# A change to a kernel

A Trainium2 kernel in Tile. Each change is traced through the code before it is run; then its result is given, and at the end why.

## The inputs

From the reference program:

~~~python
kernel_name = 'mk_sandwich_d1_jaxref_r8_b0f2b5'
~~~

The reference program's inputs, by name, type and shape:

~~~text
L0_attn_x: float32 [8, 256, 256]
L0_attn_Wq: float32 [256, 256]
L0_attn_Wk: float32 [256, 64]
L0_attn_Wv: float32 [256, 64]
L0_attn_Wo: float32 [256, 256]
L0_attn_b_out: float32 [256]
L0_ffn_w_router: float32 [8, 256]
L0_ffn_wg: float32 [8, 640, 256]
L0_ffn_wu: float32 [8, 640, 256]
L0_ffn_wd: float32 [8, 256, 640]
L0_ffn_sg: float32 [2, 640, 256]
L0_ffn_su: float32 [2, 640, 256]
L0_ffn_sd: float32 [2, 256, 640]
~~~

## The kernel

This version passes the check below. Parts that the changes do not touch are left out, as marked.

~~~python
from contextlib import ExitStack
import concourse.bass as bass
import concourse.tile as tile
from concourse import mybir
from concourse.bass import ts
from concourse.masks import make_identity
from concourse._compat import with_exitstack
F32 = mybir.dt.float32
F32R = mybir.dt.float32r
BF16 = mybir.dt.bfloat16
I32 = mybir.dt.int32
AF = mybir.ActivationFunctionType
ALU = mybir.AluOpType
AX = mybir.AxisListType
PSUM = bass.MemoryType.PSUM
P = 128
EPS = 1e-5
NEG = -1e30
HD = 8
HB = 32
SHIFT = 96
EB = 256
@with_exitstack
def attn_moe_kernel(
    ctx: ExitStack,
    tc: tile.TileContext,
    x: bass.AP,
    wq: bass.AP,
    wk: bass.AP,
    wv: bass.AP,
    wo: bass.AP,
    b_out: bass.AP,
    wr: bass.AP,
    shared: bass.AP,
    routed: bass.AP,
    rope: bass.AP,
    out: bass.AP,
):
    nc = tc.nc
    B, T, D = x.shape
    KC = D // P
    TT = T // P
    NT = B * TT
    NH = D // HD
    NSEL = routed.shape[0] // P
    WR = routed.shape[1]
    I = WR // 3 // KC
    IC = I // P
    WS = shared.shape[1]
    IS = WS // 3 // KC
    ISC = IS // P
    G = 4
    NKV = NH // G
    NK = NKV * HD
    NC = NKV // G
    J = 3
    NS = -(-NKV // J)
    KR = SHIFT + 2 * J
    QSCALE = HD**-0.5
    FT = 4
    NTOK = NT * P
    ET = EB // P
    RW = 4
    NBLK = (2 * NTOK - NSEL) // EB + NSEL
    const = ctx.enter_context(tc.tile_pool(name="const", bufs=1))
    keep = ctx.enter_context(tc.tile_pool(name="keep", bufs=1))
    dram = ctx.enter_context(
        tc.tile_pool(name="dram", bufs=1, space=bass.MemoryType.DRAM)
    )
    small = ctx.enter_context(tc.tile_pool(name="small", bufs=4))
    shared_pool = ctx.enter_context(tc.tile_pool(name="shared", bufs=1))
    ps_mm = ctx.enter_context(tc.tile_pool(name="ps_mm", bufs=5, space=PSUM))
    ps_tp = ctx.enter_context(tc.tile_pool(name="ps_tp", bufs=2, space=PSUM))
    ps_av = ctx.enter_context(tc.tile_pool(name="ps_av", bufs=1, space=PSUM))
    early = ExitStack()
    aconst = early.enter_context(tc.tile_pool(name="aconst", bufs=1))
    work = early.enter_context(tc.tile_pool(name="work", bufs=2))
    xs = keep.tile([P, NT, D], F32, name="xs")
    records = keep.tile([P, NT, 2, RW], I32, name="records")
    rows = dram.tile([NTOK, D], F32, name="rows")
    slots = dram.tile([NSEL * NTOK, RW], I32, name="slots")
    results = dram.tile([2 * NTOK + P, D], F32, name="results")
    shared_out = dram.tile([NTOK, D], F32, name="shared_out")
    ident = const.tile([P, P], F32, name="ident")
    make_identity(nc, ident)
    def load_x(b):
        nc.sync.dma_start(
            out=xs[:, ts(b, TT), :], in_=x[b].rearrange("(t p) d -> p t d", p=P)
        )
    load_x(0)
    wqkv = aconst.tile([P, KC, D + 2 * NK], F32, name="wqkv")
    for w, lo, n in ((wq, 0, D), (wk, D, NK), (wv, D + NK, NK)):
        nc.scalar.dma_start(
            out=wqkv[:, :, lo : lo + n], in_=w.rearrange("(k p) n -> p k n", p=P)
        )
    ropes = aconst.tile([P, 2, TT, HD], F32, name="ropes")
# ... lines 97 to 99 left out
    wo_sb = aconst.tile([P, KC, D], F32, name="wo_sb")
    nc.scalar.dma_start(out=wo_sb, in_=wo.rearrange("(k p) n -> p k n", p=P))
    bias = aconst.tile([P, D], F32, name="bias")
    nc.scalar.dma_start(out=bias, in_=b_out.partition_broadcast(P))
    wr_sb = const.tile([P, KC, NSEL], F32, name="wr_sb")
    nc.scalar.dma_start(out=wr_sb, in_=wr)
    mask = aconst.tile([P, P], BF16, name="mask")
    nc.gpsimd.memset(mask, 0.0)
    nc.gpsimd.affine_select(
        out=mask,
        in_=mask,
        pattern=[[-1, P]],
        compare_op=ALU.is_ge,
        fill=NEG,
        base=0,
        channel_multiplier=1,
    )
    ident_b = aconst.tile([P, P], BF16, name="ident_b")
    nc.vector.tensor_copy(ident_b, ident)
    ident_r = aconst.tile([P, P], F32R, name="ident_r")
    nc.vector.tensor_copy(ident_r, ident)
    order = const.tile([P, NSEL], F32, name="order")
    for e in range(NSEL):
        nc.gpsimd.memset(order[:, e : e + 1], float(NSEL - e))
    ones = const.tile([P, P], BF16, name="ones")
    before = const.tile([P, P], BF16, name="before")
    nc.gpsimd.memset(ones, 1.0)
    nc.gpsimd.affine_select(
        out=before,
        in_=ones,
        pattern=[[1, P]],
        compare_op=ALU.is_gt,
        fill=0.0,
        base=0,
        channel_multiplier=-1,
    )
    upto = const.tile([P, NSEL, NSEL], F32, name="upto")
    nc.gpsimd.memset(upto, 1.0)
    nc.gpsimd.affine_select(
        out=upto,
        in_=upto,
        pattern=[[1, NSEL], [-1, NSEL]],
        compare_op=ALU.is_ge,
        fill=0.0,
        base=0,
        channel_multiplier=0,
    )
    def counter(name, n, step, by_partition=0):
        i = const.tile([P, n], I32, name=f"{name}_i")
        nc.gpsimd.iota(i, pattern=[[step, n]], base=0, channel_multiplier=by_partition)
        f = const.tile([P, n], F32, name=name)
        nc.vector.tensor_copy(f, i)
        return f
    region0 = counter("region0", NSEL, NTOK)
    fills = counter("fills", NTOK // EB, EB)
    blocks = counter("blocks", NBLK, 1)
    cum = const.tile([P, NT + 1, NSEL], BF16, name="cum")
    nc.vector.memset(cum[:, 0, :], 0.0)
    place1 = aconst.tile([P, J, 1], F32, name="place1")
    nc.gpsimd.memset(place1[SHIFT:P], 1.0)
    for sign, base in ((1, 0), (-1, 1)):
        nc.gpsimd.affine_select(
            out=place1[SHIFT:P],
            in_=place1[SHIFT:P],
            pattern=[[-2 * sign, J], [0, 1]],
            compare_op=ALU.is_ge,
            fill=0.0,
            base=base,
            channel_multiplier=sign,
        )
    qAs, ksts, v_aug = [], [], []
    for i in range(3):
        t = aconst.tile([P, NS * G, T], F32R, name=f"qA_{i}")
        nc.vector.memset(t[:, (NS - 1) * G :, :].bitcast(F32), 0.0)
        qAs.append(t)
        t = aconst.tile([P, NKV, T], F32R, name=f"kst_{i}")
        nc.vector.memset(t[0:SHIFT].bitcast(F32), 0.0)
        for k0 in range(0, NKV, J):
            n = min(J, NKV - k0)
            nc.scalar.copy(
                t[SHIFT:P, k0 : k0 + n, :], place1[SHIFT:P, 0:n, :].to_broadcast([P - SHIFT, n, T])
            )
        ksts.append(t)
    for i in range(3 * TT):
        t = aconst.tile([P, NKV, 32], F32, name=f"v_aug{i}")
# ... lines 185 to 187 left out
    half = const.tile([P, FT], F32, name="half")
    nc.gpsimd.memset(half, -0.5)
    ws_sb = const.tile([P, WS], F32, name="ws_sb")
    per = NSEL * NTOK // P
    unused = aconst.tile([P, per, RW], I32, name="unused")
    nc.gpsimd.memset(unused, 0)
    nc.gpsimd.iota(
        unused[:, :, 1], pattern=[[0, per]], base=2 * NTOK, channel_multiplier=1
    )
    nc.gpsimd.memset(records, 0)
    nc.gpsimd.iota(
        records[:, :, :, 0], pattern=[[P, NT], [0, 2]], base=0, channel_multiplier=1
    )
    nc.gpsimd.iota(
        records[:, :, :, 1], pattern=[[2, NT], [1, 2]], base=0, channel_multiplier=2 * NT
    )
    def moments(mv, i, src):
        st = small.tile([P, 6], F32, tag="st", name="st")
        nc.vector.bn_stats(st, src)
        nc.vector.bn_aggr(mv[:, i, :], st)
    def rstd(mv, n):
        r = small.tile([P, n], F32, tag=f"rstd{n}", name="r")
        nc.gpsimd.tensor_scalar(r, mv[:, :, 1], EPS, None, ALU.add)
        nc.gpsimd.tensor_tensor(r, r, half[:, 0:n], ALU.pow)
        return r
    def normed(dst, src, mv, r, i):
        nc.vector.tensor_scalar(
            dst, src, mv[:, i, 0:1], r[:, i : i + 1], ALU.subtract, ALU.mult
        )
    timeline = []
    def at(when, step, *args):
        timeline.append((when, len(timeline), step, args))
    held = {}
    def clear_slots():
        nc.scalar.dma_start(out=slots.rearrange("(p r) c -> p r c", p=P), in_=unused)
    def load_shared():
        nc.scalar.dma_start(out=ws_sb, in_=shared)
    def norm1(b):
        mv = small.tile([P, TT, 2], F32, tag="mv1", name=f"mv1_{b}", bufs=2)
        for tt in range(TT):
            moments(mv, tt, xs[:, b * TT + tt, :])
        r = rstd(mv, TT)
        for tt in range(TT):
            xn = work.tile([P, D], F32, tag="xn", name=f"xn{b}_{tt}")
            normed(xn, xs[:, b * TT + tt, :], mv, r, tt)
            held["xn", b, tt] = xn
    def transposed(b, tt):
        xn = held.pop(("xn", b, tt))
        pt = ps_tp.tile([P, KC, P], F32, tag="tp", name=f"pxn{b}_{tt}")
        for k in range(KC):
            nc.tensor.transpose(pt[:, k, :], xn[:, ts(k, P)], ident)
        xnT = work.tile([P, KC, P], F32, tag="xnT", name=f"xnT{b}_{tt}", bufs=1)
        nc.scalar.copy(xnT, pt)
        held["xnT", b, tt] = xnT
    NHK = (D + NK) // HD
    H2 = HD // 2
    def project(b, tt):
        xnT = held.pop(("xnT", b, tt))
        pq = ps_tp.tile([P, D + 2 * NK], F32, tag="tp", name=f"pq{b}_{tt}")
        for k in range(KC):
# ... lines 248 to 259 left out
        ra = work.tile([P, NHK, HD], F32, tag="ra", name=f"ra{b}_{tt}", bufs=1)
        rb = work.tile([P, NHK, HD], F32, tag="rb", name=f"rb{b}_{tt}", bufs=1)
        cos, sin = ropes[:, 0, tt, :], ropes[:, 1, tt, :]
        nc.vector.tensor_tensor(
            ra, heads, cos.unsqueeze(1).to_broadcast([P, NHK, HD]), ALU.mult
        )
        for to, of in ((0, H2), (H2, 0)):
            nc.vector.tensor_tensor(
                rb[:, :, to : to + H2],
                heads[:, :, of : of + H2],
                sin[:, to : to + H2].unsqueeze(1).to_broadcast([P, NHK, H2]),
                ALU.mult,
            )
        full = work.tile([P, NHK, HD], F32, tag="full", name=f"full{b}_{tt}")
        nc.gpsimd.tensor_tensor(full, ra, rb, ALU.add)
        qs = work.tile([P, NS * G, J * HB], F32R, tag="qs", name=f"qs{b}_{tt}", bufs=1)
        ks = work.tile([P, NKV * HB], F32R, tag="ks", name=f"ks{b}_{tt}")
        held["qs", b, tt] = full, qs, ks
    def split(b, tt, i):
        full, qs, ks = held["qs", b, tt]
        if i == 0:
            to = ks.rearrange("p (h b a d) -> p h b a d", b=2, a=2, d=HD)
            of = full[:, NH:, :].unsqueeze(2).to_broadcast([P, NKV, 2, HD])
            pairs = [(to[:, :, :, 0, :], to[:, :, :, 1, :], of)]
        else:
            c, b2 = divmod(i - 1, 2)
            n = heads_in(c)
            to = qs[:, ts(c, G), 0 : n * HB].rearrange(
                "p g (j a b d) -> p j g a b d", a=2, b=2, d=HD
            )
            of = full[:, c * J * G : (c * J + n) * G, :].rearrange(
                "p (j g) d -> p j g d", g=G
            )
            pairs = [(to[:, :, :, 0, b2, :], to[:, :, :, 1, b2, :], of)]
        for low, high, of in pairs:
            nc.gpsimd.tensor_copy(high, of)
            nc.gpsimd.tensor_tensor(low, of, high, ALU.subtract)
    def heads_in(c):
        return min(J, NKV - c * J)
    def keysT(b, tt):
        ks = held["qs", b, tt][2]
        if tt == 0:
            held["kA", b] = work.tile(
# ... lines 303 to 305 left out
        pt = ps_tp.tile([P, NS, P], F32, tag="tp", name=f"pkT{b}_{tt}")
# ... lines 307 to 315 left out
        whole = NKV // J
# ... lines 317 to 319 left out
    def keys_apart(b):
        kA, kst = held.pop(("kA", b)), ksts[b % 3]
        for j in range(J):
            n = len(range(j, NKV, J))
            part = slice(HB * j, HB * j + HB)
            nc.sync.dma_start(
                out=kst[part, j:NKV:J, :].bitcast(F32), in_=kA[part, 0:n, :].bitcast(F32)
            )
    def queriesT(b, tt, c):
        qs = held["qs", b, tt][1]
        n = heads_in(c) * HB
        pt = ps_tp.tile([P, G, P], F32, tag="tp", name=f"pqT{b}_{tt}_{c}")
# ... lines 332 to 340 left out
    def maxima_of(b, tt):
        width = (tt + 1) * P
        for c in range(NS):
            per = min(512 // width, heads_in(c))
            for k0 in range(0, heads_in(c), per):
                nk = min(per, heads_in(c) - k0)
                ng = 512 // (nk * width)
                for g0 in range(0, G, ng):
                    yield c, c * J + k0, nk, g0, ng
    def maxima(b, tt, c, k0, nk, g0, ng):
        qA, kst = qAs[b % 3], ksts[b % 3]
        if ("nmx", b, tt) not in held:
            held["nmx", b, tt] = small.tile(
# ... lines 354 to 357 left out
        sc = ps_mm.tile([P, ng, nk, width], F32, tag="mm", name="sc")
# ... lines 359 to 380 left out
    def split_shift(b, tt):
        nmx = held.pop(("nmx", b, tt))
        nhl = small.tile([P, NKV, 2, G], F32R, tag="nhl", name=f"nhl{b}_{tt}", bufs=2)
        nc.vector.tensor_copy(nhl[:, :, 1, :], nmx)
        nc.vector.tensor_tensor(nhl[:, :, 0, :], nmx, nhl[:, :, 1, :], ALU.subtract)
        held["nhl", b, tt] = nhl
    def shiftT(b, tt):
        nhl = held.pop(("nhl", b, tt))
        pm = ps_tp.tile([2 * NH, P], F32, tag="tp", name=f"pm{b}_{tt}")
# ... lines 390 to 396 left out
        nm = work.tile([2 * NH, P], F32R, tag="nm", name=f"nm{b}_{tt}")
# ... lines 398 to 405 left out
    def weights_of(b, kv, s, t):
        sc = ps_mm.tile([P, G, P], F32, tag="mm", name="scT")
# ... lines 408 to 414 left out
        e = work.tile([P, G, P], F32, tag="ex", name="ex", bufs=EX)
        nc.scalar.activation(e, sc, AF.Exp, scale=QSCALE)
# ... lines 417 to 427 left out
    def values(b, c, s, t):
        if s == 0:
            held["av", b, c, t] = ps_av.tile([P, 512], F32, tag="av", name=f"av{b}_{c}_{t}")
# ... lines 431 to 440 left out
        if s == t:
            avs = work.tile([P, 512], F32, tag="avs", name="avs")
            nc.vector.tensor_copy(avs, held.pop(("av", b, c, t)))
            held["avs", b, c, t] = avs
    def softmaxed(b, c, t):
        avs = held.pop(("avs", b, c, t))
        if c == 0:
            held["cx", b, t] = work.tile([P, D], F32, tag="cx", name=f"cx{b}_{t}", bufs=4)
        cx = held["cx", b, t]
        pt = ps_tp.tile([P, G, G, 32], F32, tag="tp", name="pav")
# ... lines 451 to 454 left out
        rs = small.tile([P, G, G], F32, tag="rs", name="rs")
# ... lines 456 to 464 left out
    def contextT(b, t):
        cx = held.pop(("cx", b, t))
        pt = ps_tp.tile([P, KC, P], F32, tag="tp", name=f"pcx{b}_{t}")
        for k in range(KC):
            nc.tensor.transpose(pt[:, k, :], cx[:, ts(k, P)], ident)
        cxT = work.tile([P, KC, P], F32, tag="cxT", name=f"cxT{b}_{t}")
        nc.scalar.copy(cxT, pt)
        held["cxT", b, t] = cxT
    def projected(b, t):
        cxT = held.pop(("cxT", b, t))
        py = ps_tp.tile([P, D], F32, tag="tp", name=f"py{b}_{t}")
# ... lines 476 to 483 left out
        if t == 0:
            held["y", b] = (
                work.tile([P, TT, D], F32, tag="y", name=f"y{b}", bufs=1),
                small.tile([P, TT, 2], F32, tag="mvy", name=f"mvy{b}", bufs=2),
# ... lines 488 to 491 left out
    def norm_y(g):
        y, mvy = held["y", g]
        r = rstd(mvy, TT)
        for i in range(TT):
            normed(y[:, i, :], y[:, i, :], mvy, r, i)
    def residual(g, i):
        y, n = held["y", g][0], g * TT + i
        nc.gpsimd.tensor_tensor(xs[:, n, :], xs[:, n, :], y[:, i, :], ALU.add)
    def norm2(g):
        del held["y", g]
        mv2 = small.tile([P, TT, 2], F32, tag="mv2", name=f"mv2_{g}", bufs=2)
# ... lines 503 to 505 left out
        xn = shared_pool.tile([P, TT, D], F32, tag="x2n", name=f"x2n{g}")
# ... lines 507 to 512 left out
    def tokensT(g, i):
        if i == 0:
            held["x2T", g] = shared_pool.tile(
                [P, KC, T], F32, tag="x2T", name=f"x2T{g}", bufs=3
            )
        pt = ps_tp.tile([P, KC, P], F32, tag="tp", name=f"px2{g}_{i}")
        for k in range(KC):
            nc.tensor.transpose(pt[:, k, :], held["x2n", g][:, i, ts(k, P)], ident)
        nc.scalar.copy(held["x2T", g][:, :, ts(i, P)], pt)
    def sel(name, n=NSEL):
        return small.tile([P, TT, n] if n else [P, TT], F32, tag=name, name=name, bufs=2)
    def wide(a):
        return a.unsqueeze(2).to_broadcast([P, TT, NSEL])
    def logits(g):
        pl = ps_tp.tile([P, TT, NSEL], F32, tag="tp", name=f"pl{g}")
# ... lines 528 to 537 left out
        nc.scalar.activation(s, pl, AF.Exp, scale=-1.0)
        held["s", g] = s
    def best(s, k):
        m, eq, pr, hot = sel(f"m{k}", 0), sel("eq"), sel("pr", 0), sel(f"hot{k}")
        nc.vector.tensor_reduce(m, s, AX.X, ALU.max)
        nc.vector.tensor_tensor(eq, s, wide(m), ALU.is_equal)
        nc.vector.tensor_tensor(
            eq, eq, order.unsqueeze(1).to_broadcast([P, TT, NSEL]), ALU.mult
        )
        nc.vector.tensor_reduce(pr, eq, AX.X, ALU.max)
        nc.vector.tensor_tensor(hot, eq, wide(pr), ALU.is_equal)
        return m, hot
    def choose(g):
        s = held.pop(("s", g))
        nc.vector.tensor_scalar_add(s, s, 1.0)
        nc.vector.reciprocal(s, s)
        m1, hot1 = best(s, 1)
        nc.vector.scalar_tensor_tensor(s, hot1, -2.0, s, ALU.mult, ALU.add)
        m2, hot2 = best(s, 2)
        chosen = small.tile([P, TT, NSEL], BF16, tag="chosen", name="chosen", bufs=2)
        nc.vector.tensor_tensor(chosen, hot1, hot2, ALU.add)
        for i in range(TT):
            n = g * TT + i
            nc.vector.tensor_tensor(
                cum[:, n + 1, :], cum[:, n, :], chosen[:, i, :], ALU.add
            )
        held["hot", g] = hot1, hot2, chosen
        den = sel("den", 0)
        nc.vector.tensor_tensor(den, m1, m2, ALU.add)
        nc.vector.reciprocal(den, den)
        for k, m in enumerate((m1, m2)):
            weight = sel(f"weight{k}", 0)
            nc.vector.tensor_tensor(weight, m, den, ALU.mult)
            held["weight", g, k] = weight
    def places(g):
        hot1, hot2, chosen = held.pop(("hot", g))
        place = ps_tp.tile([P, TT, NSEL], F32, tag="tp", name=f"place{g}")
        for i in range(TT):
# ... lines 576 to 583 left out
        nc.vector.tensor_tensor(
            row, place, region0.unsqueeze(1).to_broadcast([P, TT, NSEL]), ALU.add
        )
        for k, hot in enumerate((hot1, hot2)):
            to_row = sel("to_row")
            nc.vector.tensor_tensor(to_row, hot, row, ALU.mult)
            to = small.tile([P, TT], I32, tag=f"to{k}", name=f"to{k}", bufs=2)
            row_of = sel("row_of", 0)
            nc.vector.tensor_reduce(row_of, to_row, AX.X, ALU.add)
            nc.vector.tensor_copy(to, row_of)
            held["to", g, k] = to
    def scatter(g, i):
        n = g * TT + i
        for k in range(2):
# ... lines 598 to 600 left out
            )
            put = nc.gpsimd.indirect_dma_start(
                out=slots,
                out_offset=bass.IndirectOffsetOnAxis(
                    ap=held["to", g, k][:, i : i + 1], axis=0
                ),
                in_=record,
                in_offset=None,
            )
            tc.declare_no_dep(put.ins, group="slots", reason="slots differ")
            tc.add_to_no_dep_group("slots", put.ins)
    def parts(w, ic):
        n = ic * P * KC
        gate, up = (
            w[:, lo : lo + n].rearrange("p (k i) -> p k i", k=KC) for lo in (0, n)
        )
        return gate, up, w[:, 2 * n :].rearrange("p (i d) -> p i d", d=D)
    def gate_up(w, ic, i, xT):
        gate, up, _ = parts(w, ic)
        gu = ps_mm.tile([P, 2, EB], F32, tag="mm", name="gu")
        for half, m in enumerate((gate, up)):
            for k in range(KC):
                nc.tensor.matmul(
                    gu[:, half, :],
                    lhsT=m[:, k, ts(i, P)],
                    rhs=xT[:, k, :],
                    start=(k == 0),
                    stop=(k == KC - 1),
                )
        return gu
    def down(w, ic, act, t):
        po = ps_mm.tile([P, D], F32, tag="mm", name="po")
        d = parts(w, ic)[2]
        for k in range(ic):
            nc.tensor.matmul(
                po,
                lhsT=act[:, k, ts(t, P)],
                rhs=d[:, k, :],
                start=(k == 0),
                stop=(k == ic - 1),
            )
        return po
    def shared_gate_up(b, i):
        if i == 0:
            held["act", b] = shared_pool.tile([P, ISC, T], F32, tag="sact", name=f"sact{b}")
        x2T = held["x2T", b]
        gu = gate_up(ws_sb, ISC, i, x2T)
        th = shared_pool.tile([P, T], F32, tag="th", name="th", bufs=2)
        nc.scalar.activation(th, gu[:, 0, :], AF.Tanh, scale=0.5)
        nc.vector.scalar_tensor_tensor(th, th, 1.0, gu[:, 0, :], ALU.add, ALU.mult)
        nc.vector.scalar_tensor_tensor(
            held["act", b][:, i, :], th, 0.5, gu[:, 1, :], ALU.mult, ALU.mult
        )
    def shared_down(b, t):
        po = down(ws_sb, ISC, held["act", b], t)
        if b == B - 1:
            nc.vector.tensor_copy(acc[:, b * TT + t, :], po)
            return
        ya = shared_pool.tile([P, D], F32, tag="ya", name=f"ya{b}_{t}", bufs=2)
        nc.vector.tensor_copy(ya, po)
        by_tile = shared_out.rearrange("(p n) d -> p n d", n=NT)
        nc.sync.dma_start(out=by_tile[:, b * TT + t, :], in_=ya)
    def shared_back():
        n = (B - 1) * TT
        nc.scalar.dma_start(
            out=acc[:, 0:n, :],
            in_=shared_out.rearrange("(p n) d -> p n d", n=NT)[:, 0:n, :],
        )
    def block_table():
        pc = ps_tp.tile([P, NSEL], F32, tag="tp", name="pc")
        nc.tensor.matmul(pc, lhsT=ones, rhs=cum[:, NT, :], start=True, stop=True)
        FB = NTOK // EB
        more = const.tile([P, NSEL, FB], F32, name="more")
        nc.vector.tensor_tensor(
            more,
            pc.unsqueeze(2).to_broadcast([P, NSEL, FB]),
            fills.unsqueeze(1).to_broadcast([P, NSEL, FB]),
            ALU.is_gt,
        )
        nb = const.tile([P, NSEL], F32, name="nb")
        nc.vector.tensor_reduce(nb, more, AX.X, ALU.add)
        nbs = nb.unsqueeze(1).to_broadcast([P, NSEL, NSEL])
        run = const.tile([P, NSEL, NSEL], F32, name="run")
        nc.vector.tensor_tensor(run, upto, nbs, ALU.mult)
        end = const.tile([P, NSEL], F32, name="end")
        nc.vector.tensor_reduce(end, run, AX.X, ALU.add)
        final = const.tile([P, 1], F32, name="final")
        nc.vector.tensor_scalar_add(final, end[:, NSEL - 1 : NSEL], -1.0)
        block = const.tile([P, NBLK], F32, name="block")
        nc.vector.tensor_scalar(block, blocks, final, None, ALU.min)
        shape = [P, NBLK, NSEL]
        def by_expert(a):
            return a.unsqueeze(1).to_broadcast(shape)
        def by_block(a):
            return a.unsqueeze(2).to_broadcast(shape)
        def summed(name, a):
            t = const.tile([P, NBLK], F32, name=name)
            nc.vector.tensor_reduce(t, a, AX.X, ALU.add)
            return t
        past = const.tile(shape, F32, name="past")
        nc.vector.tensor_tensor(past, by_expert(end), by_block(block), ALU.is_le)
        expert = summed("expert", past)
        which = const.tile([P, NBLK], I32, name="which")
        nc.vector.tensor_copy(which, expert)
        nc.vector.tensor_tensor(past, past, by_expert(nb), ALU.mult)
        start = summed("start", past)
        nc.vector.tensor_tensor(start, block, start, ALU.subtract)
        nc.vector.tensor_scalar_mul(start, start, float(EB))
        first = const.tile([P, NBLK], I32, name="first")
        nc.vector.scalar_tensor_tensor(
            first, expert, float(NTOK), start, ALU.mult, ALU.add
        )
        return which, first
    def gathered(dst, src, idx):
        nc.gpsimd.indirect_dma_start(
            out=dst,
            out_offset=None,
            in_=src,
            in_offset=bass.IndirectOffsetOnAxis(ap=idx, axis=0),
        )
    def number(engine, a, b, most):
        return engine.value_load(a[0:1, b : b + 1], min_val=0, max_val=most)
    def fetch_weights(b):
        held["w", b] = wpool.tile([P, 1, WR], F32, tag="w", name=f"w{b}")
        e = number(nc.sync, which, b, NSEL - 1)
        nc.sync.dma_start(
            out=held["w", b],
            in_=routed.rearrange("(e p) w -> p e w", p=P)[:, bass.ds(e, 1), :],
        )
    def fetch_records(b):
        held["of", b] = ffn.tile([P, ET, RW], I32, tag="of", name=f"of{b}", bufs=6)
        s = number(nc.gpsimd, first, b, NSEL * NTOK - EB)
        nc.gpsimd.dma_start(
            out=held["of", b],
            in_=slots[bass.ds(s, EB), :].rearrange("(p t) c -> p t c", t=ET),
        )
    def fetch_rows(b):
        held["xg", b] = [
            ffn.tile([P, D], F32, tag="xg", name=f"xg{b}_{t}", bufs=4 * ET)
            for t in range(ET)
        ]
        for t in range(ET):
            gathered(held["xg", b][t], rows, held["of", b][:, t, 0:1])
    def block_gate_up(w, xg, b):
        pt = ps_tp.tile([P, KC, EB], F32, tag="tp", name=f"pxg{b}")
        for t in range(ET):
            for k in range(KC):
                nc.tensor.transpose(pt[:, k, ts(t, P)], xg[t][:, ts(k, P)], ident)
        xgT = ffn.tile([P, KC, EB], F32, tag="xgT", name=f"xgT{b}")
        nc.scalar.copy(xgT, pt)
        act = ffn.tile([P, IC, EB], F32, tag="act", name=f"act{b}")
        for i in range(IC):
            gu = gate_up(w, IC, i, xgT)
            sg = ffn.tile([P, EB], F32, tag="sg", name="sg", bufs=3)
            nc.scalar.activation(sg, gu[:, 0, :], AF.Silu)
            nc.vector.tensor_tensor(act[:, i, :], sg, gu[:, 1, :], ALU.mult)
        return act
    def block_down(w, b, act):
        of = held.pop(("of", b))
        for t in range(ET):
            po = down(w, IC, act, t)
            y = ffn.tile([P, D], F32, tag="yb", name=f"yb{b}_{t}", bufs=4)
            nc.vector.tensor_scalar(y, po, of[:, t, 2:3].bitcast(F32), None, ALU.mult)
            nc.gpsimd.indirect_dma_start(
                out=results,
                out_offset=bass.IndirectOffsetOnAxis(ap=of[:, t, 1:2], axis=0),
                in_=y,
                in_offset=None,
            )
    def fetch_results(g):
        held["ye", g] = ffn.tile([P, FT, 2, D], F32, tag="ye", name=f"ye{g}", bufs=4)
        nc.sync.dma_start(
            out=held["ye", g],
            in_=results[0 : 2 * NTOK, :].rearrange("(p n k) d -> p n k d", n=NT, k=2)[
                :, ts(g, FT), :, :
            ],
        )
    def finish(g, tiles):
        some = slice(tiles[0], tiles[-1] + 1)
        y0, y1 = (held["ye", g][:, some, k, :] for k in range(2))
        lo, n = g * FT + tiles[0], len(tiles)
        a = acc[:, lo : lo + n, :]
        nc.gpsimd.tensor_tensor(y0, y0, y1, ALU.add)
        nc.vector.tensor_tensor(a, a, y0, ALU.add)
        mv3 = small.tile([P, n, 2], F32, tag="mv3", name=f"mv3_{g}", bufs=2)
        for j in range(n):
            moments(mv3, j, a[:, j, :])
        r = rstd(mv3, n)
        mr = small.tile([P, n], F32, tag="mr", name="mr", bufs=2)
        nc.vector.scalar_tensor_tensor(mr, mv3[:, :, 0], -1.0, r, ALU.mult, ALU.mult)
        for j in range(n):
            nc.scalar.activation(
                a[:, j, :], a[:, j, :], AF.Identity, scale=r[:, j : j + 1], bias=mr[:, j : j + 1]
            )
        nc.vector.tensor_tensor(a, a, xs[:, lo : lo + n, :], ALU.add)
        nc.sync.dma_start(
            out=out.rearrange("b (t p) d -> p (b t) d", p=P)[:, lo : lo + n, :], in_=a
        )
    EX = 9
    at(-0.9, clear_slots)
    at(-0.5, load_shared)
    for b in range(B):
# ... lines 803 to 822 left out
        for c in range(NC):
            for t in range(TT):
# ... lines 825 to 830 left out
                if c == NC - 1:
                    at(when + 0.15, contextT, b, t)
                    at(when + 0.19, projected, b, t)
        last = b == B - 1
        a = b + (1.175 if last else 1.22)
        at(a, norm_y, b)
        for t in range(TT):
            at(a + 0.02 + 0.01 * t, residual, b, t)
        at(a + 0.07, norm2, b)
        for t in range(TT):
            at(a + 0.12 + 0.02 * t, tokensT, b, t)
        at(a + 0.16, logits, b)
        at(a + 0.2, choose, b)
        at(a + 0.26, places, b)
        for t in range(TT):
            at(a + 0.28 + 0.03 * t, scatter, b, t)
    spans = {b: (b + 1.45, b + 2.45) for b in range(B - 4)}
    spans[B - 4] = B - 2.55, B - 1.4
    spans[B - 3] = B - 1.4, B - 0.1
    spans[B - 2] = B, B + 0.8
    for b, (a, z) in spans.items():
        step = (z - a) / (ISC + 2 * TT)
        for i in range(ISC):
            at(a + step * i, shared_gate_up, b, i)
        for t in range(TT):
            at(a + step * (ISC + 2 * t), shared_down, b, t)
    def free_early():
        nonlocal acc, wpool, ffn
        early.close()
        late = ctx.enter_context(tc.tile_pool(name="late", bufs=1))
        acc = late.tile([P, NT, D], F32, name="acc")
        wpool = ctx.enter_context(tc.tile_pool(name="wpool", bufs=3))
        ffn = ctx.enter_context(tc.tile_pool(name="ffn", bufs=2))
    def make_table():
        nonlocal which, first
        which, first = block_table()
    acc = wpool = ffn = which = first = None
    AHEAD = 2
    at(B + 0.26, free_early)
    at(B + 0.44, make_table)
    at(B + 0.5, fetch_weights, 0)
    at(B + 0.51, fetch_weights, 1)
    for b in range(AHEAD + 1):
        at(B + 0.56 + 0.01 * b, fetch_records, b)
    for b in range(AHEAD):
        at(B + 0.6 + 0.01 * b, fetch_rows, b)
    with tc.manual_schedule():
        for _, _, step, args in sorted(timeline, key=lambda e: e[:2]):
            step(*args)
    pending = None
    for b in range(NBLK):
        if b + AHEAD + 1 < NBLK:
            fetch_records(b + AHEAD + 1)
        if b + AHEAD < NBLK:
            fetch_weights(b + AHEAD)
            fetch_rows(b + AHEAD)
        w = held.pop(("w", b))[:, 0, :]
        act = block_gate_up(w, held["xg", b], b)
        if pending is not None:
            block_down(*pending)
        pending = (w, b, act)
        if b == NBLK // 2:
            shared_back()
    block_down(*pending)
    for i in range(ISC):
        shared_gate_up(B - 1, i)
    for t in range(TT):
        shared_down(B - 1, t)
    NF = NT // FT
    for g in range(NF - 1):
        fetch_results(g)
        finish(g, range(FT))
    fetch_results(NF - 1)
    finish(NF - 1, range(FT - TT))
    finish(NF - 1, range(FT - TT, FT))
def _rope_constants(np, T, dim, theta=10000.0):
    f = np.float32
    inv = (f(1.0) / np.power(f(theta), np.arange(0, dim, 2, dtype=f) / f(dim))).astype(f)
    freqs = np.outer(np.arange(T, dtype=f), inv).astype(f)
    cos, sin = np.cos(freqs), np.sin(freqs)
    both = np.stack([np.concatenate([cos, cos], 1), np.concatenate([-sin, sin], 1)])
    return np.ascontiguousarray(
        both.reshape(2, T // 128, 128, dim).transpose(2, 0, 1, 3).astype(f)
    )
def kernel(**inputs):
# ... lines 916 to 918 left out
    def given(name):
        return np.asarray(inputs["L0_" + name])
    def rows_inner(w):
        u, o, i = w.shape
        return np.ascontiguousarray(w.reshape(u, o, i // 128, 128).transpose(0, 3, 2, 1))
    x = given("attn_x")
    D = x.shape[2]
    arrays = {"x": x}
    for name in ("Wq", "Wk", "Wv", "Wo", "b_out"):
        arrays[name] = given("attn_" + name)
    arrays["w_router"] = rows_inner(given("ffn_w_router")[None])[0]
    def laid_out(w):
        return rows_inner(w).transpose(1, 0, 2, 3).reshape(128, w.shape[0], -1)
    sg, su, sd = (given("ffn_" + name) for name in ("sg", "su", "sd"))
    one = [w.reshape(1, -1, D) for w in (sg, su)] + [sd.transpose(1, 0, 2).reshape(1, D, -1)]
    arrays["shared"] = np.concatenate([laid_out(w)[:, 0] for w in one], 1)
    three = [laid_out(given("ffn_" + name)) for name in ("wg", "wu", "wd")]
    arrays["routed"] = np.concatenate(three, 2).transpose(1, 0, 2).reshape(-1, three[0].shape[2] * 3)
    arrays["rope"] = _rope_constants(np, x.shape[1], HD)
    nc = bacc.Bacc("TRN2", target_bir_lowering=False, num_devices=1)
    fed, args = {}, []
    for name, a in arrays.items():
        a = np.ascontiguousarray(a)
        fed[f"in_{name}"] = a
        args.append(
            nc.dram_tensor(
                f"in_{name}", a.shape, mybir.dt.from_np(a.dtype), kind="ExternalInput"
            ).ap()
        )
    args.append(nc.dram_tensor("out_0", x.shape, F32, kind="ExternalOutput").ap())
    with tile.TileContext(nc) as tc:
        attn_moe_kernel(tc, *args)
    return run(nc, [fed], core_ids=[0]).results[0]["out_0"]
~~~

## The check

Each version is built for the chip and then run in the instruction-level simulator with its race detector on. The run must end, and the outputs must be finite and agree with the reference within bounds. A version can fail by a data race, a semaphore race, a deadlock, NaN or inf, wrong values, a read of memory that it has not written, or a refusal by the build. The simulator fills memory that was never written with NaN and refuses most reads of bytes that still belong to an earlier tile. Tile gives a tile its slot at its first write; tiles of one tag take their slots in the order in which the code first writes them, while other ready work may be reordered; a deadlock over slots is found when the kernel is built.

## Change 1, to the kernel above

~~~diff
--- before.py
+++ after.py
@@ -152,7 +152,7 @@
         return f
     region0 = counter("region0", NSEL, NTOK)
     fills = counter("fills", NTOK // EB, EB)
-    blocks = counter("blocks", NBLK, 1)
+    blocks = counter("blocks", NBLK - NSEL, 1)
     cum = const.tile([P, NT + 1, NSEL], BF16, name="cum")
     nc.vector.memset(cum[:, 0, :], 0.0)
     place1 = aconst.tile([P, J, 1], F32, name="place1")
@@ -645,6 +645,11 @@
             held["act", b] = shared_pool.tile([P, ISC, T], F32, tag="sact", name=f"sact{b}")
         x2T = held["x2T", b]
         gu = gate_up(ws_sb, ISC, i, x2T)
+        if b == B - 1:
+            sg = shared_pool.tile([P, T], F32, tag="th", name="sg", bufs=2)
+            nc.scalar.activation(sg, gu[:, 0, :], AF.Silu)
+            nc.vector.tensor_tensor(held["act", b][:, i, :], sg, gu[:, 1, :], ALU.mult)
+            return
         th = shared_pool.tile([P, T], F32, tag="th", name="th", bufs=2)
         nc.scalar.activation(th, gu[:, 0, :], AF.Tanh, scale=0.5)
         nc.vector.scalar_tensor_tensor(th, th, 1.0, gu[:, 0, :], ALU.add, ALU.mult)
@@ -654,7 +659,9 @@
     def shared_down(b, t):
         po = down(ws_sb, ISC, held["act", b], t)
         if b == B - 1:
-            nc.vector.tensor_copy(acc[:, b * TT + t, :], po)
+            j = (b * TT + t) % FT
+            y = held["ye", b * TT // FT][:, j, 0, :]
+            nc.vector.tensor_tensor(acc[:, b * TT + t, :], po, y, ALU.add)
             return
         ya = shared_pool.tile([P, D], F32, tag="ya", name=f"ya{b}_{t}", bufs=2)
         nc.vector.tensor_copy(ya, po)
@@ -669,12 +676,12 @@
     def block_table():
         pc = ps_tp.tile([P, NSEL], F32, tag="tp", name="pc")
         nc.tensor.matmul(pc, lhsT=ones, rhs=cum[:, NT, :], start=True, stop=True)
-        FB = NTOK // EB
+        FB = NTOK // EB - 1
         more = const.tile([P, NSEL, FB], F32, name="more")
         nc.vector.tensor_tensor(
             more,
             pc.unsqueeze(2).to_broadcast([P, NSEL, FB]),
-            fills.unsqueeze(1).to_broadcast([P, NSEL, FB]),
+            fills[:, 1:].unsqueeze(1).to_broadcast([P, NSEL, FB]),
             ALU.is_gt,
         )
         nb = const.tile([P, NSEL], F32, name="nb")
@@ -686,27 +693,27 @@
         nc.vector.tensor_reduce(end, run, AX.X, ALU.add)
         final = const.tile([P, 1], F32, name="final")
         nc.vector.tensor_scalar_add(final, end[:, NSEL - 1 : NSEL], -1.0)
-        block = const.tile([P, NBLK], F32, name="block")
+        block = const.tile([P, NBLK - NSEL], F32, name="block")
         nc.vector.tensor_scalar(block, blocks, final, None, ALU.min)
-        shape = [P, NBLK, NSEL]
+        shape = [P, NBLK - NSEL, NSEL]
         def by_expert(a):
             return a.unsqueeze(1).to_broadcast(shape)
         def by_block(a):
             return a.unsqueeze(2).to_broadcast(shape)
         def summed(name, a):
-            t = const.tile([P, NBLK], F32, name=name)
+            t = const.tile([P, NBLK - NSEL], F32, name=name)
             nc.vector.tensor_reduce(t, a, AX.X, ALU.add)
             return t
         past = const.tile(shape, F32, name="past")
         nc.vector.tensor_tensor(past, by_expert(end), by_block(block), ALU.is_le)
         expert = summed("expert", past)
-        which = const.tile([P, NBLK], I32, name="which")
+        which = const.tile([P, NBLK - NSEL], I32, name="which")
         nc.vector.tensor_copy(which, expert)
         nc.vector.tensor_tensor(past, past, by_expert(nb), ALU.mult)
         start = summed("start", past)
         nc.vector.tensor_tensor(start, block, start, ALU.subtract)
-        nc.vector.tensor_scalar_mul(start, start, float(EB))
-        first = const.tile([P, NBLK], I32, name="first")
+        nc.vector.tensor_scalar(start, start, 1.0, float(EB), ALU.add, ALU.mult)
+        first = const.tile([P, NBLK - NSEL], I32, name="first")
         nc.vector.scalar_tensor_tensor(
             first, expert, float(NTOK), start, ALU.mult, ALU.add
         )
@@ -721,19 +728,25 @@
     def number(engine, a, b, most):
         return engine.value_load(a[0:1, b : b + 1], min_val=0, max_val=most)
     def fetch_weights(b):
-        held["w", b] = wpool.tile([P, 1, WR], F32, tag="w", name=f"w{b}")
-        e = number(nc.sync, which, b, NSEL - 1)
+        w = held["w", b] = wpool.tile([P, WR], F32, tag="w", name=f"w{b}")
+        if b < NSEL:
+            nc.sync.dma_start(out=w, in_=routed[ts(b, P), :])
+            return
+        e = number(nc.sync, which, b - NSEL, NSEL - 1)
         nc.sync.dma_start(
-            out=held["w", b],
+            out=w.unsqueeze(1),
             in_=routed.rearrange("(e p) w -> p e w", p=P)[:, bass.ds(e, 1), :],
         )
     def fetch_records(b):
         held["of", b] = ffn.tile([P, ET, RW], I32, tag="of", name=f"of{b}", bufs=6)
-        s = number(nc.gpsimd, first, b, NSEL * NTOK - EB)
-        nc.gpsimd.dma_start(
-            out=held["of", b],
-            in_=slots[bass.ds(s, EB), :].rearrange("(p t) c -> p t c", t=ET),
-        )
+        if b < NSEL:
+            engine = nc.sync if b < 2 else nc.gpsimd
+            of = slots[b * NTOK : b * NTOK + EB, :]
+        else:
+            engine = nc.gpsimd
+            s = number(engine, first, b - NSEL, NSEL * NTOK - EB)
+            of = slots[bass.ds(s, EB), :]
+        engine.dma_start(out=held["of", b], in_=of.rearrange("(p t) c -> p t c", t=ET))
     def fetch_rows(b):
         held["xg", b] = [
             ffn.tile([P, D], F32, tag="xg", name=f"xg{b}_{t}", bufs=4 * ET)
@@ -761,12 +774,14 @@
             po = down(w, IC, act, t)
             y = ffn.tile([P, D], F32, tag="yb", name=f"yb{b}_{t}", bufs=4)
             nc.vector.tensor_scalar(y, po, of[:, t, 2:3].bitcast(F32), None, ALU.mult)
-            nc.gpsimd.indirect_dma_start(
+            put = nc.gpsimd.indirect_dma_start(
                 out=results,
                 out_offset=bass.IndirectOffsetOnAxis(ap=of[:, t, 1:2], axis=0),
                 in_=y,
                 in_offset=None,
             )
+            tc.declare_no_dep(put.ins, group="results", reason="rows differ")
+            tc.add_to_no_dep_group("results", put.ins)
     def fetch_results(g):
         held["ye", g] = ffn.tile([P, FT, 2, D], F32, tag="ye", name=f"ye{g}", bufs=4)
         nc.sync.dma_start(
@@ -775,26 +790,41 @@
                 :, ts(g, FT), :, :
             ],
         )
-    def finish(g, tiles):
-        some = slice(tiles[0], tiles[-1] + 1)
-        y0, y1 = (held["ye", g][:, some, k, :] for k in range(2))
-        lo, n = g * FT + tiles[0], len(tiles)
-        a = acc[:, lo : lo + n, :]
-        nc.gpsimd.tensor_tensor(y0, y0, y1, ALU.add)
-        nc.vector.tensor_tensor(a, a, y0, ALU.add)
+    def halves(tiles):
+        return [tiles[i : i + 2] for i in range(0, len(tiles), 2)]
+    def of_both(g, tiles):
+        for some in halves(tiles):
+            y0, y1 = (held["ye", g][:, some[0] : some[-1] + 1, k, :] for k in range(2))
+            nc.gpsimd.tensor_tensor(y0, y0, y1, ALU.add)
+    def span(g, tiles):
+        return slice(g * FT + tiles[0], g * FT + tiles[-1] + 1)
+    def with_shared(g, tiles):
+        a = acc[:, span(g, tiles), :]
+        y = held["ye", g][:, tiles[0] : tiles[-1] + 1, 0, :]
+        nc.vector.tensor_tensor(a, a, y, ALU.add)
+    def third_norm(g, tiles):
+        n = len(tiles)
         mv3 = small.tile([P, n, 2], F32, tag="mv3", name=f"mv3_{g}", bufs=2)
-        for j in range(n):
-            moments(mv3, j, a[:, j, :])
+        for i, j in enumerate(tiles):
+            moments(mv3, i, acc[:, g * FT + j, :])
         r = rstd(mv3, n)
+        held["norm", g, tiles[0]] = mv3, r
+    def scaled(g, tiles):
+        mv3, r = held.pop(("norm", g, tiles[0]))
+        n = len(tiles)
         mr = small.tile([P, n], F32, tag="mr", name="mr", bufs=2)
-        nc.vector.scalar_tensor_tensor(mr, mv3[:, :, 0], -1.0, r, ALU.mult, ALU.mult)
-        for j in range(n):
+        nc.gpsimd.tensor_tensor(mr, mv3[:, :, 0], r, ALU.mult)
+        nc.gpsimd.tensor_scalar(mr, mr, -1.0, None, ALU.mult)
+        for i, j in enumerate(tiles):
+            a = acc[:, g * FT + j, :]
             nc.scalar.activation(
-                a[:, j, :], a[:, j, :], AF.Identity, scale=r[:, j : j + 1], bias=mr[:, j : j + 1]
-            )
-        nc.vector.tensor_tensor(a, a, xs[:, lo : lo + n, :], ALU.add)
+                a, a, AF.Identity, scale=r[:, i : i + 1], bias=mr[:, i : i + 1]
+            )
+    def with_residual(g, tiles):
+        n = span(g, tiles)
+        nc.vector.tensor_tensor(acc[:, n, :], acc[:, n, :], xs[:, n, :], ALU.add)
         nc.sync.dma_start(
-            out=out.rearrange("b (t p) d -> p (b t) d", p=P)[:, lo : lo + n, :], in_=a
+            out=out.rearrange("b (t p) d -> p (b t) d", p=P)[:, n, :], in_=acc[:, n, :]
         )
     EX = 9
     at(-0.9, clear_slots)
@@ -840,6 +870,12 @@
         for t in range(TT):
             at(a + 0.12 + 0.02 * t, tokensT, b, t)
         at(a + 0.16, logits, b)
+        if last:
+            at(a + 0.161, choose, b)
+            at(a + 0.22, places, b)
+            for t in range(TT):
+                at(a + 0.221, scatter, b, t)
+            continue
         at(a + 0.2, choose, b)
         at(a + 0.26, places, b)
         for t in range(TT):
@@ -859,7 +895,7 @@
         early.close()
         late = ctx.enter_context(tc.tile_pool(name="late", bufs=1))
         acc = late.tile([P, NT, D], F32, name="acc")
-        wpool = ctx.enter_context(tc.tile_pool(name="wpool", bufs=3))
+        wpool = ctx.enter_context(tc.tile_pool(name="wpool", bufs=3, reuse_waits="tile"))
         ffn = ctx.enter_context(tc.tile_pool(name="ffn", bufs=2))
     def make_table():
         nonlocal which, first
@@ -867,13 +903,13 @@
     acc = wpool = ffn = which = first = None
     AHEAD = 2
     at(B + 0.26, free_early)
-    at(B + 0.44, make_table)
-    at(B + 0.5, fetch_weights, 0)
-    at(B + 0.51, fetch_weights, 1)
-    for b in range(AHEAD + 1):
-        at(B + 0.56 + 0.01 * b, fetch_records, b)
-    for b in range(AHEAD):
-        at(B + 0.6 + 0.01 * b, fetch_rows, b)
+    at(B + 0.27, fetch_weights, 0)
+    at(B + 0.28, fetch_weights, 1)
+    for b in range(2):
+        at(B + 0.4, fetch_records, b)
+        at(B + 0.401, fetch_rows, b)
+    at(B + 0.41, make_table)
+    at(B + 0.45, fetch_records, 2)
     with tc.manual_schedule():
         for _, _, step, args in sorted(timeline, key=lambda e: e[:2]):
             step(*args)
@@ -884,7 +920,7 @@
         if b + AHEAD < NBLK:
             fetch_weights(b + AHEAD)
             fetch_rows(b + AHEAD)
-        w = held.pop(("w", b))[:, 0, :]
+        w = held.pop(("w", b))
         act = block_gate_up(w, held["xg", b], b)
         if pending is not None:
             block_down(*pending)
@@ -892,17 +928,33 @@
         if b == NBLK // 2:
             shared_back()
     block_down(*pending)
-    for i in range(ISC):
-        shared_gate_up(B - 1, i)
-    for t in range(TT):
-        shared_down(B - 1, t)
     NF = NT // FT
-    for g in range(NF - 1):
-        fetch_results(g)
-        finish(g, range(FT))
-    fetch_results(NF - 1)
-    finish(NF - 1, range(FT - TT))
-    finish(NF - 1, range(FT - TT, FT))
+    full, most, rest = (range(n, z) for n, z in ((0, FT), (0, FT - TT), (FT - TT, FT)))
+    behind = {
+        0: [(fetch_results, g) for g in range(NF)],
+        4: [(of_both, 0, full)],
+        5: [(with_shared, 0, full), (of_both, 1, full)],
+        6: [(third_norm, 0, full)],
+        7: [(scaled, 0, full), (with_shared, 1, full), (of_both, 2, full)],
+        8: [(third_norm, 1, full), (of_both, 3, full), (with_residual, 0, full)],
+        9: [(scaled, 1, full), (with_shared, 2, full)],
+        10: [(third_norm, 2, full), (with_residual, 1, full)],
+        11: [(scaled, 2, full), (with_shared, 3, most), (third_norm, 3, most)],
+    }
+    with tc.manual_schedule():
+        for i in range(ISC + TT):
+            if i < ISC:
+                shared_gate_up(B - 1, i)
+            else:
+                shared_down(B - 1, i - ISC)
+            for step, *args in behind.get(i, ()):
+                step(*args)
+        third_norm(NF - 1, rest)
+        scaled(NF - 1, most)
+        with_residual(2, full)
+        scaled(NF - 1, rest)
+        with_residual(NF - 1, most)
+        with_residual(NF - 1, rest)
 def _rope_constants(np, T, dim, theta=10000.0):
     f = np.float32
     inv = (f(1.0) / np.power(f(theta), np.arange(0, dim, 2, dtype=f) / f(dim))).astype(f)
~~~

### Trace

1. The diff, in order.
   - `blocks`, `block`, `expert`, `start`, `which`, `first` and `past` shrink from NBLK to NBLK - NSEL.
   - `shared_gate_up` for b = B-1 uses Silu into a tile `sg` of tag "th". `shared_down` for B-1 adds `held["ye", ...]` to `po`.
   - `more` uses `fills[:, 1:]` with FB one smaller; `start` gets +1 before the multiplication.
   - `fetch_weights`, `fetch_records`: static addresses for b < NSEL, and records 0 and 1 move to the sync queue. The weight tile is 2-D.
   - The `results` scatters join a no-dependency group.
   - `finish` is split into `of_both`, `with_shared`, `third_norm`, `scaled`, `with_residual`.
   - Timeline: `choose`, `places`, `scatter` of the last batch move earlier, as do weights, records, rows and table. `wpool` gets `reuse_waits="tile"`.
   - The tail runs under `manual_schedule` with the `behind` table.

2. Sizes. `behind` names g = 0..3 and tile range FT-TT, so the code is written for NF = 4, NT = 16, NTOK = 2048. A non-empty `most` and `rest` suggest TT = 2, B = 8. NBLK - NSEL = (4096 - NSEL)//256, which is 15 for NSEL up to 256. ISC is not printed as a number.

3. Does the table still cover every token? `fills[:, 1:]` is 256, 512, ..., 1792 (7 values). An expert with n tokens has nb = ceil(n/256) - 1 for n > 0, and 0 for n = 0. Block b < NSEL reads `slots[b * NTOK : b * NTOK + EB]`, the first 256 slots. Extra block j has expert = count of `end <= j`; `start` = j minus earlier extras, then (start + 1)*256. The first extra of an expert begins at slot 256, and the seventh at 1792, ending at 2048. The extras total at most floor((4096 - 2)/256) = 15, which fits. Coverage is exact.

4. Could there be no extras? Then `final` = -1, `block` = -1, `end <= -1` is false, expert = 0, start = (-1 + 1)*256 = 0 and first = 0. Both loaded values are in range, and expert 0's first block is repeated with equal data. With extras, j past the last is clamped to `final`, giving an expert below NSEL. Bounds hold, including NSEL*NTOK - EB.

5. Index offsets: `which` and `first` are read at b - NSEL only for b >= NSEL, so 0..14. `make_table` at B+0.41 runs before the main loop. The early calls use b = 0, 1, 2: weights 0, 1; records 0, 1, 2; rows 0, 1. Main-loop trip 0 then fetches records 3, weights 2, rows 2. No block is skipped or fetched twice, provided NSEL is at least 3 for `fetch_records(2)` to need no table; even otherwise the table is made first.

6. Timeline of the last batch: a = B + 0.175. `norm2` is at B+0.245, `tokensT` at +0.295 and +0.315, `logits` at +0.335, `choose` at +0.336, `places` at +0.395, both scatters at +0.396. Records follow at +0.4 and rows at +0.401. `continue` skips the old calls, so none is made twice. `cum[:, NT, :]` is complete from `choose` before `make_table`. The bodies of `places`, `scatter` and `norm2` are partly left out.

7. `free_early` at +0.26 precedes weight loads at +0.27. Do steps after it use early tiles? `choose`, `logits` and `tokensT` use const, small and shared pools in the printed lines; `y` was last read in the residuals at +0.195 and +0.205. The weight load waits on early releases at the head of the sync queue, but those come from steps already issued, so no cycle forms. The meaning of `reuse_waits="tile"` is not printed.

8. Weights: `routed[ts(b, P), :]` is rows b*128..b*128+127, the same rows as `(e p)` with e = b. `w.unsqueeze(1)` is [P, 1, WR] against [P, 1, WR]. `parts(w, ...)` slices the 2-D tile as before. Shapes agree.

9. Shared expert: the old form is 0.5*(tanh(x/2) + 1)*x*up, which is silu(x)*up. `sg` reads PSUM `gu` on ScalarE; VectorE then reads `sg` in SBUF and one PSUM input. The Trainium skill's PSUM page permits at most one PSUM tensor input for VectorE, and this line has one. `shared_down` likewise has `po` in PSUM and `y` in SBUF.

10. Who sums `ye` for `shared_down`? b*TT + t = 14, 15, so group 3, j = 2, 3. `of_both(3, full)` is at i = 8; `shared_down` comes at i = ISC, ISC + 1. This needs ISC >= 9, and key 11 needs ISC + TT >= 12. If key 11 were missed, `scaled(NF - 1, most)` would pop a missing name. ISC is not shown as a number; the table is evidently written for 12 or more trips.

11. Tail arithmetic: groups 0 to 2 each get `of_both`, `with_shared`, `third_norm`, `scaled`, `with_residual` once, in that order (1: keys 5, 7, 8, 9, 10). Group 3 `most` gets `with_shared` and the norm at 11, and `rest` gets its sum in `shared_down` and the norm after the loop. `acc` 0..13 comes from `shared_back`; 14 and 15 from `shared_down`. All 16 tiles are written and stored.

12. Slots in the tail: `mv3` and `mr` have bufs=2. Two norms are open at most (`most`, `rest`), and each is scaled before a third is made. `ye` has bufs=4 for four groups. "th" has two slots, each consumed in the same call. No wait points forward.

13. The no-dependency group on `results`: do the rows really differ? A real slot names a distinct result row. An unused slot names 2*NTOK + p, with p shared by `per` neighbouring slots, so t = 0 and t = 1 of a part-filled block write the same spare row. A clamped repeat block rewrites real rows as well. The Trainium skill's DMA page states that two DMAs through one queue are not ordered. The values: repeats recompute the same records and weights, so the bytes are equal. Spare rows lie past `results[0 : 2 * NTOK, :]` and are never read. The results therefore stay right; whether the detector objects to overlapping writes inside a declared group is not shown by the code.

14. Is the read of `results` still ordered? `fetch_results` is outside the group, so its dependence on each scatter stays, as the `slots` reads outside their group depend on scatters declared in the same form.

15. Weighing: arithmetic, names, bounds, slots and ordering close. The riskiest new access is the scatter into `results`, where `declare_no_dep` removes ordering between writes that can coincide; equal bytes and unread spare rows close it for values, leaving a data race as the main alternative. The forecast is a pass, held with moderate confidence.

Verdict before the run: it passes the check (chance of passing: 62 in 100).

### Result

The version failed with a data race.

~~~text
RaceCondition: Single-core race (core 0)
WRITE(results_88) without proper synchronization with prior op WRITE(results_88) that updates DMASW5_49 to 192, but this WRITE only waited on DMASW5_49 >= 176. Both are SDMA packets (numbered per (queue, engine) ring, over the whole run, in the order their producers registered them): prior is packets on SWDGE queue 0 (qPoolDynamic) engines 0,1,2,3,4,5,6,7 (#93 on engine 0); current is packets on SWDGE queue 0 (qPoolDynamic) engines 0,1,2,3,4,5,6,7 (#94 on engine 0): the two DMAs spray these bytes over their engines differently (or the simulator does not know which engine moves which byte of on [cut]
Prior Instruction I-6716 :  PL DMACopy wait:S[DVE_49]>=1062 out=[dt.float32@results_88_set:[[256, 4224], [1, 256]]] in=[dt.float32@yb9_0_6712_set:[[256, 128], [1, 256]], dt.int32@of9_6228_set+1:[[8, 128], [1, 1]], R[Pool_last_index_6714]] queue=qPoolDynamic mode=Copy oob_is_err=True cce_op=AluOpType.bypass single_packet=False ant_dge_precooked=False  update:S[DMASW5_49]+=16
Current Instruction I-6727 :  PL DMACopy wait:S[DVE_49]>=1063 out=[dt.float32@results_88_set:[[256, 4224], [1, 256]]] in=[dt.float32@yb9_1_6723_set:[[256, 128], [1, 256]], dt.int32@of9_6228_set+5:[[8, 128], [1, 1]], R[Pool_last_index_6725]] queue=qPoolDynamic mode=Copy oob_is_err=True cce_op=AluOpType.bypass single_packet=False ant_dge_precooked=False  update:S[DMASW6_49]+=16
~~~

## Trying a fix

Step 13 found this fault. I-6716 and I-6727 are block 9's scatters, t = 0 and t = 1, into `results_88`; the latter needs DMASW5_49 at 192 but waited only on 176. Equal bytes order nothing. The declared group "results" must go; distinct spare rows would leave clamped repeats.

~~~diff
--- before.py
+++ after.py
@@ -775,5 +775,5 @@
             y = ffn.tile([P, D], F32, tag="yb", name=f"yb{b}_{t}", bufs=4)
             nc.vector.tensor_scalar(y, po, of[:, t, 2:3].bitcast(F32), None, ALU.mult)
-            put = nc.gpsimd.indirect_dma_start(
+            nc.gpsimd.indirect_dma_start(
                 out=results,
                 out_offset=bass.IndirectOffsetOnAxis(ap=of[:, t, 1:2], axis=0),
@@ -781,6 +781,4 @@
                 in_offset=None,
             )
-            tc.declare_no_dep(put.ins, group="results", reason="rows differ")
-            tc.add_to_no_dep_group("results", put.ins)
     def fetch_results(g):
         held["ye", g] = ffn.tile([P, FT, 2, D], F32, tag="ye", name=f"ye{g}", bufs=4)
~~~

Without the group, Tile again orders each scatter into `results` after the earlier one, as in the version that passed, so spare rows and clamped repeats are covered. No tile or slot count changes. The added waits point only backwards in program order. The remaining risk is a second fault that the race hid, in the tail's manual order or the early fetches, whose printed arithmetic closes. Chance of passing: 90 in 100.

The patched version passed the check.

The run confirms that restoring Tile's order between the `results` scatters clears the race; the patched version was not run on a chip. It also orders scatters whose rows differ, so the overlap that the declaration sought is given up. "must go" is too strong: a distinct spare row for every unused slot, with each clamped block sent to unused slots of its own, could keep the group. `pattern=[[0, per]]` still lets one scatter repeat a spare row.

## Why change 1 failed

A no-dependency group is sound only where its writes share no destination row, or where something else orders those that do. The message reports two writes without that order, and the Trainium skill's DMA page agrees: one queue does not order two DMAs. The message prints the whole of `results_88` as the output and not the rows; within one block the real rows are distinct, so only spare rows can coincide there. The kernel before the change had no such declaration for `results`, so Tile ordered these scatters.

On a chip (not run), outputs should survive: spare rows are never read, and repeated blocks write equal bytes. Only the checker objects.

The trace in hindsight. The forecast was wrong. Step 13 found the collision, "write the same spare row", then left it with "whether the detector objects to overlapping writes inside a declared group is not shown by the code". Step 15 closed it "for values", though the check fails on unordered writes whatever their bytes. Its opening claim that "ordering" closes is false for these scatters. Step 13 itself cited that a queue gives no order.

Step 13 named the `per` slots that share a row but missed a consequence: a single scatter can repeat an index too, which the DMA page says must be unique. The patched version leaves that as it was before the change. Step 4 settled clamped blocks as "repeated with equal data" without noting that they rewrite real rows; step 13 did note it. That is a second overlap, which the patched version orders along with the first. Step 14 concerns only the reads of `results`, which the patch does not touch.

To carry over. When a change declares indirect scatters independent, enumerate the destination rows including padding and clamped repeats. Overlap between two such scatters that nothing orders is a race for this check even when the bytes are equal or never read.
